# A change to a kernel

A Trainium2 kernel in Tile for eight cores. Each change is traced through the code before it is run; then its result is given, and at the end why.

## The inputs

From the reference program:

~~~python
kernel_name = 'mk_seq_preln_d1_jaxref_r8_f2696e'
_drawn_inputs = setup_float32
def setup_float32(seed: int=0):
    np.random.seed(seed)
    _w = jnp.asarray
    def _L0_attn_setup():
        import jax, jax.numpy as jnp
        import numpy as np
        NUM_HEADS = 16
        HIDDEN = 128
        HEAD = HIDDEN // NUM_HEADS
        key = jax.random.key(0)
        k1, k2 = jax.random.split(key)
        embeddings = jax.random.normal(k1, (4, 256, HIDDEN), dtype=jnp.float32)
        w_qkv = jax.random.normal(k2, (HIDDEN, 3 * HIDDEN), dtype=jnp.float32) * (1.0 / np.sqrt(HIDDEN))
        return {'embeddings': embeddings, 'w_qkv': w_qkv}
    _L0_attn_in = _L0_attn_setup()
    def _L0_ffn_setup():
        import jax, jax.numpy as jnp
        import numpy as np
        EPS = 1e-09
        key = jax.random.key(0)
        k1, k2, k3, k4 = jax.random.split(key, 4)
        B, T, H, D, E = (2, 256, 128, 128, 8)
        x = jax.random.normal(k1, (B, T, H), dtype=jnp.float32)
        gate_w = jax.random.normal(k2, (E, H), dtype=jnp.float32) * 0.02
        gate_up_proj = jax.random.normal(k3, (E, H, 2 * D), dtype=jnp.float32) * 0.02
        down_proj = jax.random.normal(k4, (E, D, H), dtype=jnp.float32) * 0.02
        return {'x': x, 'gate_w': gate_w, 'gate_up_proj': gate_up_proj, 'down_proj': down_proj}
    _L0_ffn_in = _L0_ffn_setup()
    _d = {'L0_attn_embeddings': _L0_attn_in['embeddings'], 'L0_attn_w_qkv': _L0_attn_in['w_qkv'], 'L0_ffn_gate_w': _L0_ffn_in['gate_w'], 'L0_ffn_gate_up_proj': _L0_ffn_in['gate_up_proj'], 'L0_ffn_down_proj': _L0_ffn_in['down_proj']}
    _x0 = _d['L0_attn_embeddings']
    _d['L0_attn_embeddings'] = jax.random.normal(jax.random.fold_in(jax.random.key(0), 1), (16, 512, 128), dtype=_x0.dtype)
    del _x0
    return _d
def setup_float32(seed=0):
    import zlib
    import numpy as np
    out = dict(_drawn_inputs(seed))
    spreads = {}
    factors = {'L0_ffn_gate_w': 8.0, 'L0_ffn_gate_up_proj': 8.0, 'L0_ffn_down_proj': 8.0}
    for name, (base, spread) in spreads.items():
        noise = np.random.default_rng([zlib.crc32(name.encode()), seed]).standard_normal(out[name].shape)
        drawn = base * np.exp(spread * noise) if base else spread * noise
        out[name] = jnp.asarray(drawn.astype(out[name].dtype))
    for name, factor in factors.items():
        out[name] = (out[name] * factor).astype(out[name].dtype)
    return out
def setup_inputs():
    return {k: jnp.asarray(v).astype(jnp.bfloat16) for k, v in setup_float32(0).items()}
~~~

## The kernel

This version passes the check below.

~~~python
import math
import concourse.bass as bass
from concourse import mybir
from concourse.masks import make_identity
F32 = mybir.dt.float32
BF16 = mybir.dt.bfloat16
ACT = mybir.ActivationFunctionType
ALU = mybir.AluOpType
AX = mybir.AxisListType
ENG = mybir.EngineType
NCORE = 8
H = 16
D = 8
HID = 128
NE = 8
SCALE = 1.0 / math.sqrt(128.0)
GROUPS = [list(range(8))]
BLOCKS = [(0, 0, 2), (0, 2, 2), (1, 0, 2), (1, 2, 2)]
def input_shard_spec():
    return {"L0_attn_embeddings": (("core_a", "core_b", "hbm"), None, None)}
def kernel(tc, ins, outs):
    nc = tc.nc
    x_d = ins["L0_attn_embeddings"]
    w_d = ins["L0_attn_w_qkv"]
    gw_d = ins["L0_ffn_gate_w"]
    gu_d = ins["L0_ffn_gate_up_proj"]
    dp_d = ins["L0_ffn_down_proj"]
    out_d = outs[0]
    PSUM = bass.MemoryType.PSUM
    DRAM = bass.MemoryType.DRAM
    with (
        tc.tile_pool(name="const", bufs=1) as cp,
        tc.tile_pool(name="work", bufs=2) as wp,
        tc.tile_pool(name="pt", bufs=5) as pp,
        tc.tile_pool(name="dr", bufs=2, space=DRAM) as drp,
        tc.tile_pool(name="ps_s", bufs=2, space=PSUM) as ps_s,
        tc.tile_pool(name="ps_f", bufs=2, space=PSUM) as ps_f,
        tc.tile_pool(name="ps_o", bufs=1, space=PSUM) as ps_o,
        tc.tile_pool(name="ps_m", bufs=1, space=PSUM) as ps_m,
    ):
        x_sb = cp.tile([128, 2, 4, HID], BF16, name="x_sb")
        xr = x_d.rearrange("b (p t) h -> p b t h", t=4)
        nc.sync.dma_start(out=x_sb[:, 0], in_=xr[:, 0])
        w_sb = cp.tile([128, 384], BF16, name="w_sb")
        nc.scalar.dma_start(out=w_sb[:], in_=w_d[:, :])
        nc.sync.dma_start(out=x_sb[:, 1], in_=xr[:, 1])
        gw_sb = cp.tile([NE, HID], BF16, name="gw_sb")
        nc.sync.dma_start(out=gw_sb[:], in_=gw_d[:, :])
        gu_sb = cp.tile([128, NE, 256], BF16, name="gu_sb")
        nc.sync.dma_start(out=gu_sb[:], in_=gu_d.rearrange("e h q -> h e q"))
        dp_sb = cp.tile([128, NE, HID], BF16, name="dp_sb")
        nc.sync.dma_start(out=dp_sb[:], in_=dp_d.rearrange("e q h -> q e h"))
        epsb = cp.tile([128, 1], F32, name="epsb")
        nc.vector.memset(epsb[:], 1e-5)
        idb = cp.tile([128, 128], BF16, name="idb")
        idf = cp.tile([128, 128], F32, name="idf")
        mask = cp.tile([128, H], F32, name="mask")
        nhalf = cp.tile([128, 8], F32, name="nhalf")
        vaug = cp.tile([128, 2, 4, H, 9], BF16, name="vaug")
        make_identity(nc, idb[:])
        nc.gpsimd.memset(mask[:], 1.0)
        nc.gpsimd.affine_select(
            out=mask[:], in_=mask[:], compare_op=ALU.is_ge, fill=0.0, base=0,
            pattern=[[-8, H]], channel_multiplier=1,
        )
        nc.gpsimd.affine_select(
            out=mask[:], in_=mask[:], compare_op=ALU.is_ge, fill=0.0, base=7,
            pattern=[[8, H]], channel_multiplier=-1,
        )
        nc.gpsimd.memset(nhalf[:], -0.5)
        nc.gpsimd.memset(vaug[:], 1.0)
        make_identity(nc, idf[:])
        kT = [cp.tile([128, 512], BF16, name=f"kT{b}") for b in range(2)]
        qT = [cp.tile([128, 512], BF16, name=f"qT{b}") for b in range(2)]
        qm = [[cp.tile([128, 512], BF16, name=f"qm{b}_{h}") for h in range(H)] for b in range(2)]
        xnT = [cp.tile([128, 512], BF16, name=f"xnT{b}") for b in range(2)]
        gwT = cp.tile([128, NE], F32, name="gwT")
        def ln_stats(src, nt):
            st = wp.tile([128, nt, 6], F32, name=f"st{nt}")
            mv = wp.tile([128, nt, 2], F32, name=f"mv{nt}")
            for t in range(nt):
                nc.vector.bn_stats(st[:, t, :], src[:, t, :])
            for t in range(nt):
                nc.vector.bn_aggr(mv[:, t, :], st[:, t, :])
            return mv
        def ln_rstd_pool(mv, nt):
            rs = wp.tile([128, nt], F32, name=f"rs{nt}")
            nc.gpsimd.tensor_scalar(rs[:], mv[:, :, 1], 1e-5, None, op0=ALU.add)
            nc.gpsimd.tensor_tensor(out=rs[:], in0=rs[:], in1=nhalf[:, :nt], op=ALU.pow)
            return rs
        def ln_rstd_act(mv, nt):
            rs = wp.tile([128, nt], F32, name=f"rs{nt}")
            nc.scalar.activation(rs[:], mv[:, :, 1], ACT.Sqrt, bias=epsb[:])
            nc.vector.reciprocal(rs[:], rs[:])
            return rs
        def ln_apply(xn, src, mv, rs, t):
            nc.vector.tensor_scalar(
                xn, src, mv[:, t, 0:1], rs[:, t : t + 1], op0=ALU.subtract, op1=ALU.mult
            )
        def stage_a(b):
            S = {}
            def stats():
                S["mv"] = ln_stats(x_sb[:, b], 4)
                S["rs"] = ln_rstd_act(S["mv"], 4) if b == 0 else ln_rstd_pool(S["mv"], 4)
                S["xn"] = wp.tile([128, 4, HID], BF16, name="xn")
            def trans():
                for t in range(4):
                    ln_apply(S["xn"][:, t, :], x_sb[:, b, t, :], S["mv"], S["rs"], t)
                tp = ps_m.tile([128, 512], BF16, name="tp", tag="m")
                for t in range(4):
                    nc.tensor.transpose(tp[:, t * 128 : (t + 1) * 128], S["xn"][:, t, :], idb[:])
                nc.vector.tensor_copy(xnT[b][:], tp[:])
            def qk():
                kp = ps_f.tile([128, 512], F32, name="kp", tag="f")
                nc.tensor.matmul(kp[:], w_sb[:, 128:256], xnT[b][:], start=True, stop=True)
                qp = ps_m.tile([128, 512], F32, name="qp", tag="m")
                nc.tensor.matmul(qp[:], w_sb[:, 0:128], xnT[b][:], start=True, stop=True)
                if b == 0:
                    nc.scalar.copy(kT[b][:], kp[:])
                else:
                    nc.vector.tensor_copy(kT[b][:], kp[:])
                nc.vector.tensor_copy(qT[b][:], qp[:])
            def v():
                vp = ps_f.tile([128, 4, H, D], F32, name="vp", tag="f")
                for t in range(4):
                    nc.tensor.matmul(
                        vp[:, t], xnT[b][:, t * 128 : (t + 1) * 128], w_sb[:, 256:384],
                        start=True, stop=True,
                    )
                nc.vector.tensor_copy(vaug[:, b, :, :, 0:8], vp[:])
            return stats, trans, qk, v
        def make_mask(b, h, eng):
            eng.tensor_scalar(
                qm[b][h][:], qT[b][:], mask[:, h : h + 1], 1.0, op0=ALU.mult, op1=ALU.mult
            )
        def attn_slot(blk, i, o_ps):
            b, t0, nt = BLOCKS[blk]
            q0, nq = t0 * 128, nt * 128
            nh = 2 // nt
            heads = [i * nh + j for j in range(nh)]
            s_ps = ps_s.tile([128, nh, 4, nq], F32, name=f"s_ps{nt}", tag="s")
            for j, h in enumerate(heads):
                for kc in range(4):
                    nc.tensor.matmul(
                        s_ps[:, j, kc], kT[b][:, kc * 128 : (kc + 1) * 128],
                        qm[b][h][:, q0 : q0 + nq], start=True, stop=True,
                    )
            p = pp.tile([128, nh, 4, nq], BF16, name=f"p{nt}", tag="p")
            nc.scalar.activation(p[:], s_ps[:], ACT.Exp, scale=SCALE)
            def pv():
                for j, h in enumerate(heads):
                    for qt in range(nt):
                        for kc in range(4):
                            nc.tensor.matmul(
                                o_ps[:, qt, h, :], p[:, j, kc, qt * 128 : (qt + 1) * 128],
                                vaug[:, b, kc, h, :],
                                start=(h == 0 and qt == 0 and kc == 0), stop=(kc == 3),
                                skip_group_check=True,
                            )
            return pv
        class Post:
            def __init__(self, blk, o_ps, last):
                self.b, self.t0, self.nt = BLOCKS[blk]
                self.o_ps, self.last = o_ps, last
                self.tok = self.nt * 128
                self.ne = 2 // self.nt
                self.gu, self.tbs = {}, {}
            def norm(self):
                nt, o_ps = self.nt, self.o_ps
                rec = wp.tile([128, nt, H], F32, name=f"rec{nt}")
                nc.vector.reciprocal(rec[:], o_ps[:, :, :, 8])
                ctx = wp.tile([128, nt, H, D], F32, name=f"ctx{nt}")
                nc.vector.tensor_tensor(
                    out=ctx[:], in0=o_ps[:, :, :, 0:8],
                    in1=rec[:].unsqueeze(3).to_broadcast([128, nt, H, D]), op=ALU.mult,
                )
                self.x1 = wp.tile([128, nt, HID], F32, name=f"x1{nt}", bufs=3)
                nc.vector.tensor_tensor(
                    out=self.x1[:], in0=ctx[:].rearrange("p t h d -> p t (h d)"),
                    in1=x_sb[:, self.b, self.t0 : self.t0 + nt, :], op=ALU.add,
                )
                self.mv = ln_stats(self.x1, nt)
                self.rs = ln_rstd_pool(self.mv, nt)
            def ln2(self):
                nt = self.nt
                h2 = wp.tile([128, nt, HID], F32, name=f"h2{nt}")
                for t in range(nt):
                    ln_apply(h2[:, t, :], self.x1[:, t, :], self.mv, self.rs, t)
                hp = ps_m.tile([128, nt * 128], F32, name=f"hp{nt}", tag="m")
                for t in range(nt):
                    nc.tensor.transpose(hp[:, t * 128 : (t + 1) * 128], h2[:, t, :], idf[:])
                self.h2T32 = wp.tile([128, nt * 128], F32, name=f"h2T32{nt}")
                nc.vector.tensor_copy(self.h2T32[:], hp[:])
                self.h2T = wp.tile([128, nt * 128], BF16, name=f"h2T{nt}")
                nc.vector.tensor_copy(self.h2T[:], self.h2T32[:])
            def logits(self):
                nt = self.nt
                bc = [128, nt, NE]
                lg = ps_m.tile([128, nt, NE], F32, name=f"lg{nt}", tag="m")
                for t in range(nt):
                    nc.tensor.matmul(
                        lg[:, t, :], self.h2T32[:, t * 128 : (t + 1) * 128], gwT[:],
                        start=True, stop=True,
                    )
                mx = wp.tile([128, nt], F32, name=f"mx{nt}")
                nc.vector.tensor_reduce(out=mx[:], in_=lg[:], op=ALU.max, axis=AX.X)
                self.sh = sh = wp.tile(bc, F32, name=f"sh{nt}")
                nc.vector.tensor_tensor(
                    out=sh[:], in0=lg[:], in1=mx[:].unsqueeze(2).to_broadcast(bc), op=ALU.subtract
                )
            def route(self):
                nt = self.nt
                bc = [128, nt, NE]
                pe = wp.tile(bc, F32, name=f"pe{nt}")
                nc.scalar.activation(pe[:], self.sh[:], ACT.Exp)
                sm = wp.tile([128, nt], F32, name=f"sm{nt}")
                nc.vector.tensor_reduce(out=sm[:], in_=pe[:], op=ALU.add, axis=AX.X)
                nc.vector.reciprocal(sm[:], sm[:])
                pn = wp.tile(bc, F32, name=f"pn{nt}")
                nc.vector.tensor_tensor(
                    out=pn[:], in0=pe[:], in1=sm[:].unsqueeze(2).to_broadcast(bc), op=ALU.mult
                )
                top = wp.tile([128, nt, 8], F32, name=f"top{nt}")
                for t in range(nt):
                    nc.vector.max(out=top[:, t, :], in_=pn[:, t, :])
                s2 = wp.tile([128, nt], F32, name=f"s2{nt}")
                nc.vector.scalar_tensor_tensor(
                    out=s2[:], in0=top[:, :, 0], scalar=1e-9, in1=top[:, :, 1],
                    op0=ALU.add, op1=ALU.add,
                )
                nc.vector.reciprocal(s2[:], s2[:])
                nc.vector.memset(top[:, :, 2:8], -1.0)
                rem = wp.tile(bc, F32, name=f"rem{nt}")
                for t in range(nt):
                    nc.vector.match_replace(
                        out=rem[:, t, :], in_to_replace=top[:, t, :],
                        in_values=pn[:, t, :], imm_value=0.0,
                    )
                sel = wp.tile(bc, F32, name=f"sel{nt}")
                nc.vector.tensor_tensor(out=sel[:], in0=pn[:], in1=rem[:], op=ALU.subtract)
                nc.vector.tensor_tensor(
                    out=sel[:], in0=sel[:], in1=s2[:].unsqueeze(2).to_broadcast(bc), op=ALU.mult
                )
                s3 = wp.tile([128, nt], F32, name=f"s3{nt}")
                nc.vector.tensor_reduce(out=s3[:], in_=sel[:], op=ALU.add, axis=AX.X)
                nc.vector.tensor_scalar(s3[:], s3[:], 1e-9, None, op0=ALU.add)
                nc.vector.reciprocal(s3[:], s3[:])
                self.r = wp.tile([128, NE, nt], BF16, name=f"r{nt}")
                nc.vector.scalar_tensor_tensor(
                    out=self.r[:].rearrange("p e t -> p t e"), in0=sel[:], scalar=0.5,
                    in1=s3[:].unsqueeze(2).to_broadcast(bc),
                    op0=ALU.mult, op1=ALU.mult,
                )
                self.c = wp.tile([128, NE, self.tok], BF16, name=f"c{nt}")
            def rbc_dma(self):
                nt = self.nt
                rt = ps_m.tile([NE * nt, 128], BF16, name=f"rt{nt}", tag="m")
                nc.tensor.transpose(rt[:], self.r[:].rearrange("p e t -> p (e t)"), idb[:])
                rts = wp.tile([NE * nt, 128], BF16, name=f"rts{nt}")
                nc.vector.tensor_copy(rts[:], rt[:])
                rd = drp.tile([NE * nt, 128], BF16, name=f"rd{nt}")
                nc.sync.dma_start(out=rd[:], in_=rts[:])
                self.rb = wp.tile([128, NE, self.tok], BF16, name=f"rb{nt}")
                nc.sync.dma_start(
                    out=self.rb[:].rearrange("p e q -> p (e q)"),
                    in_=rd[:].rearrange("a q -> (a q)").unsqueeze(0).to_broadcast([128, NE * self.tok]),
                )
            def rbc_pe(self):
                nt, n = self.nt, 2 * self.ne
                self.rb = []
                per = 4 // self.nt
                for i in range(NE // per):
                    rb = ps_s.tile([128, per, self.tok], F32, name=f"rbp{nt}", tag="s")
                    for e in range(per):
                        for t in range(nt):
                            nc.tensor.matmul(
                                rb[:, e, t * 128 : (t + 1) * 128],
                                self.r[:, i * per + e, t : t + 1].to_broadcast([128, 128]), idb[:],
                                start=True, stop=True,
                            )
                    self.rb += [rb[:, k * n : (k + 1) * n, :] for k in range(per // n)]
            def gu_mm(self, i, w, gu=None):
                ne, tok = self.ne, self.tok
                if w == 0:
                    if gu is None:
                        gu = ps_f.tile([128, 2, ne, tok], F32, name=f"gu{self.nt}", tag="f")[:]
                    self.gu[i] = gu
                for j in range(ne):
                    nc.tensor.matmul(
                        self.gu[i][:, w, j], gu_sb[:, i * ne + j, w * 128 : (w + 1) * 128],
                        self.h2T[:], start=True, stop=True,
                    )
            def glu(self, i):
                ne, tok, gu = self.ne, self.tok, self.gu[i]
                th = wp.tile([128, ne, tok], BF16, name="th", tag="th")
                nc.scalar.activation(th[:], gu[:, 0], ACT.Tanh, scale=0.5)
                ta = wp.tile([128, ne, tok], BF16, name="ta", tag="ta")
                nc.vector.scalar_tensor_tensor(
                    out=ta[:], in0=th[:], scalar=1.0, in1=gu[:, 0], op0=ALU.add, op1=ALU.mult
                )
                if i % 2 == 0:
                    self.tbs[i // 2] = wp.tile([128, 2, ne, tok], BF16, name="tb", tag="tb", bufs=6)
                nc.vector.tensor_tensor(
                    out=self.tbs[i // 2][:, i % 2], in0=ta[:], in1=gu[:, 1], op=ALU.mult
                )
            def group(self, i, gu=None):
                self.gu_mm(i, 0, gu)
                self.gu_mm(i, 1, gu)
                self.glu(i)
            def scale(self, i, eng):
                n = 2 * self.ne
                sl = slice(i * n, (i + 1) * n)
                rb = self.rb[i] if isinstance(self.rb, list) else self.rb[:, sl, :]
                eng.tensor_tensor(
                    out=self.c[:, sl, :], in0=self.tbs[i][:].rearrange("p a e q -> p (a e) q"),
                    in1=rb, op=ALU.mult,
                )
            def down(self):
                for t in range(self.nt):
                    self.down_mm(t)
                self.emit()
            def down_mm(self, t):
                nt = self.nt
                if t == 0:
                    self.dn = ps_m.tile([128, nt, HID], F32, name=f"dn{nt}", tag="m")
                dn = self.dn
                if True:
                    for e in range(NE):
                        nc.tensor.matmul(
                            dn[:, t, :], self.c[:, e, t * 128 : (t + 1) * 128], dp_sb[:, e, :],
                            start=(e == 0), stop=(e == NE - 1),
                        )
            def emit(self):
                nt, dn = self.nt, self.dn
                ob = wp.tile([128, nt * HID], BF16, name=f"ob{nt}")
                nc.vector.tensor_tensor(
                    out=ob[:], in0=self.x1[:].rearrange("p t h -> p (t h)"),
                    in1=dn[:].rearrange("p t h -> p (t h)"), op=ALU.add,
                )
                every = wp.tile([128, NCORE, nt * HID], BF16, name=f"every{nt}")
                with tc.collective(replica_groups=GROUPS, shared_outs=[every[:]], sems=1) as cc:
                    (recv,) = cc.sems
                    inc = cc.remote_dma_broadcast_einops(
                        every[:], ob[:], remote_sem=recv, repeat="R p f -> S p R f"
                    )
                    cc.wait_inc(recv, inc, acquire=[every[:]])
                ov = out_d.rearrange("(r b) (p t) h -> b p r t h", b=2, t=4)
                nc.sync.dma_start(
                    out=ov[self.b, :, :, self.t0 : self.t0 + nt, :],
                    in_=every[:].rearrange("p r (t h) -> p r t h", h=HID),
                )
        a0 = stage_a(0)
        a1 = stage_a(1)
        slots = [(blk, i) for blk in range(len(BLOCKS)) for i in range(8 * BLOCKS[blk][2])]
        pending = []
        sched = {}
        def at(s, f):
            sched.setdefault(s, []).append(f)
        with tc.manual_schedule(engines={ENG.PE, ENG.Activation}):
            for f in a0[:3]:
                f()
            for h in range(3):
                make_mask(0, h, nc.vector)
            for s, (blk, i) in enumerate(slots):
                nt = BLOCKS[blk][2]
                if i == 0:
                    o_ps = ps_o.tile([128, nt, H, 9], F32, name=f"o_ps{nt}", tag="o")
                pv = attn_slot(blk, i, o_ps)
                if s == 0:
                    a0[3]()
                if s < 13:
                    make_mask(0, s + 3, nc.vector)
                if s == 2:
                    gwp = ps_m.tile([128, NE], BF16, name="gwp", tag="m")
                    nc.tensor.transpose(gwp[:], gw_sb[:], idb[0:NE, 0:NE])
                    nc.vector.tensor_copy(gwT[:], gwp[:])
                if s in (3, 5, 7, 9):
                    a1[(s - 3) // 2]()
                if 12 <= s < 28:
                    make_mask(1, s - 12, nc.gpsimd)
                if len(pending) == 2:
                    pending.pop(0)()
                pending.append(pv)
                for f in sched.pop(s, []):
                    f()
                if i == 8 * nt - 1 and blk < len(BLOCKS) - 1:
                    P = Post(blk, o_ps, False)
                    at(s + 2, P.norm)
                    at(s + 6, P.ln2)
                    at(s + 8, P.logits)
                    at(s + 10, P.route)
                    at(s + 14, P.rbc_dma)
                    nu = 4 * nt
                    for g in range(nu):
                        k = s + 8 + (3 * g + 1) // 2
                        at(k, lambda P=P, g=g: P.gu_mm(g, 0))
                        at(k, lambda P=P, g=g: P.gu_mm(g, 1))
                        at(k + 1, lambda P=P, g=g: P.glu(g))
                    for g in range(nu // 2):
                        at(max(s + 20, s + 8 + 3 * g + 4), lambda P=P, g=g: P.scale(g, nc.gpsimd))
                    for t in range(nt):
                        at(s + 26 + t, lambda P=P, t=t: P.down_mm(t))
                    at(s + 26 + nt, P.emit)
            for pv in pending:
                pv()
            for s in sorted(sched):
                for f in sched[s]:
                    f()
            P = Post(len(BLOCKS) - 1, o_ps, True)
            P.norm()
            P.ln2()
            P.logits()
            for g in range(2 * P.nt):
                P.group(g)
            P.route()
            for g in range(2 * P.nt, 4 * P.nt):
                P.group(g)
            P.rbc_pe()
            for g in range(2 * P.nt):
                P.scale(g, nc.vector)
            P.down()
~~~

## The check

Each version is built for the chip and then run in the instruction-level simulator with its race detector on. The run must end, and the outputs must be finite and agree with the reference within bounds. A version can fail by a data race, a semaphore race, a deadlock, NaN or inf, wrong values, a read of memory that it has not written, or a refusal by the build. The simulator fills memory that was never written with NaN and refuses most reads of bytes that still belong to an earlier tile. Tile gives a tile its slot at its first write; tiles of one tag take their slots in the order in which the code first writes them, while other ready work may be reordered; a deadlock over slots is found when the kernel is built. The race detector takes semaphore waits and drains, with what follows from them, as order. Queue order serves between TensorE's matmuls and transposes, except in the row-tile case below; on another engine it does not order a compute instruction's write after an earlier compute instruction's read, whatever the distance. It also counts as data races, when nothing orders them, two engines on one PSUM bank and 32-partition quadrant, reads included; two matmuls from different row tiles of one tiling mode into one bank and quadrant; and two Pool instructions in which different Q7 cores both read or both write the same 16 partitions, the cores being counted from each operand's start partition. A wait on an engine's compute instruction covers its earlier compute instructions. Most reads of SBUF or PSUM bytes last written under another tensor's name are refused, padding included.

## Change 1, to the kernel above

~~~diff
--- before.py
+++ after.py
@@ -15,6 +15,7 @@
 NE = 8
 SCALE = 1.0 / math.sqrt(128.0)
 GROUPS = [list(range(8))]
+F2MAX = 40.0
 BLOCKS = [(0, 0, 2), (0, 2, 2), (1, 0, 2), (1, 2, 2)]
 def input_shard_spec():
     return {"L0_attn_embeddings": (("core_a", "core_b", "hbm"), None, None)}
@@ -50,31 +51,155 @@
         nc.sync.dma_start(out=gu_sb[:], in_=gu_d.rearrange("e h q -> h e q"))
         dp_sb = cp.tile([128, NE, HID], BF16, name="dp_sb")
         nc.sync.dma_start(out=dp_sb[:], in_=dp_d.rearrange("e q h -> q e h"))
+        warm = cp.tile([128, 512], BF16, name="warm")
         epsb = cp.tile([128, 1], F32, name="epsb")
-        nc.vector.memset(epsb[:], 1e-5)
+        thr = cp.tile([1, 1], F32, name="thr")
+        nhalf = cp.tile([128, 8], F32, name="nhalf")
+        vaug = cp.tile([128, 2, 4, H, 9], BF16, name="vaug")
+        vsafe = cp.tile([128, 2, 4, H, 9], BF16, name="vsafe")
         idb = cp.tile([128, 128], BF16, name="idb")
         idf = cp.tile([128, 128], F32, name="idf")
         mask = cp.tile([128, H], F32, name="mask")
-        nhalf = cp.tile([128, 8], F32, name="nhalf")
-        vaug = cp.tile([128, 2, 4, H, 9], BF16, name="vaug")
+        bd = cp.tile([128, H, D], F32, name="bd")
+        xres = cp.tile([128, 2, 4, HID], F32, name="xres")
+        nc.vector.memset(warm[:], 0.0)
+        nc.vector.memset(epsb[:], 1e-5)
+        nc.vector.memset(thr[:], -F2MAX)
+        nc.vector.memset(nhalf[:], -0.5)
+        nc.vector.memset(vaug[:, :, :, :, 8:9], 1.0)
+        def head_select(t, pat):
+            nc.gpsimd.memset(t, 1.0)
+            nc.gpsimd.affine_select(
+                out=t, in_=t, compare_op=ALU.is_ge, fill=0.0, base=0,
+                pattern=[[-8, H]] + pat, channel_multiplier=1,
+            )
+            nc.gpsimd.affine_select(
+                out=t, in_=t, compare_op=ALU.is_ge, fill=0.0, base=7,
+                pattern=[[8, H]] + pat, channel_multiplier=-1,
+            )
+        head_select(mask[:], [])
+        head_select(bd[:], [[0, D]])
         make_identity(nc, idb[:])
-        nc.gpsimd.memset(mask[:], 1.0)
-        nc.gpsimd.affine_select(
-            out=mask[:], in_=mask[:], compare_op=ALU.is_ge, fill=0.0, base=0,
-            pattern=[[-8, H]], channel_multiplier=1,
-        )
-        nc.gpsimd.affine_select(
-            out=mask[:], in_=mask[:], compare_op=ALU.is_ge, fill=0.0, base=7,
-            pattern=[[8, H]], channel_multiplier=-1,
-        )
-        nc.gpsimd.memset(nhalf[:], -0.5)
-        nc.gpsimd.memset(vaug[:], 1.0)
-        make_identity(nc, idf[:])
+        nc.gpsimd.tensor_copy(xres[:, 0], x_sb[:, 0])
+        nc.gpsimd.tensor_copy(xres[:, 1], x_sb[:, 1])
         kT = [cp.tile([128, 512], BF16, name=f"kT{b}") for b in range(2)]
         qT = [cp.tile([128, 512], BF16, name=f"qT{b}") for b in range(2)]
         qm = [[cp.tile([128, 512], BF16, name=f"qm{b}_{h}") for h in range(H)] for b in range(2)]
         xnT = [cp.tile([128, 512], BF16, name=f"xnT{b}") for b in range(2)]
         gwT = cp.tile([128, NE], F32, name="gwT")
+        def warm_pe(n):
+            for _ in range(n):
+                wps = ps_s.tile([128, 512], F32, name="wps", tag="s")
+                nc.tensor.matmul(wps[:], warm[:, 0:128], warm[:], start=True, stop=True)
+        def guard_gram():
+            gp = ps_f.tile([128, 2, 128], F32, name="gp", tag="f")
+            for i in range(2):
+                wi = w_sb[:, i * 128 : (i + 1) * 128]
+                nc.tensor.matmul(gp[:, i], wi, wi, start=True, stop=True)
+            g0 = wp.tile([128, 128], F32, name="g0")
+            nc.scalar.copy(g0[:], gp[:, 0])
+            return gp, g0
+        def guard_norms(gp, g0):
+            g1 = wp.tile([128, 128], F32, name="g1")
+            nc.vector.tensor_tensor(out=g1[:], in0=g0[:], in1=gp[:, 1], op=ALU.mult)
+            g2 = wp.tile([128, 128], F32, name="g2")
+            gr = wp.tile([128, 1], F32, name="gr")
+            nc.vector.scalar_tensor_tensor(
+                out=g2[:], in0=g1[:], scalar=1.0, in1=bd[:].rearrange("p h d -> p (h d)"),
+                op0=ALU.mult, op1=ALU.mult, accum_out=gr[:],
+            )
+            fp = ps_f.tile([1, H], F32, name="fp", tag="f")
+            nc.tensor.matmul(fp[:], gr[:], mask[:], start=True, stop=True)
+            return fp
+        def guard_flag(fp):
+            scr = wp.tile([1, H], F32, name="scr")
+            flag = wp.tile([1, 1], F32, name="flag")
+            nc.scalar.activation(scr[:], fp[:], ACT.Relu, bias=thr[:], accum_out=flag[:])
+            return flag
+        def safe_attention():
+            sp = wp
+            xnTs = cp.tile([128, 2, 512], BF16, name="xnTs")
+            kTs = cp.tile([128, 2, 512], BF16, name="kTs")
+            qTs = cp.tile([128, 2, 512], BF16, name="qTs")
+            att = cp.tile([128, 2, 4, HID], F32, name="att")
+            nc.gpsimd.memset(vsafe[:], 1.0)
+            for b in range(2):
+                for t in range(4):
+                    xt = x_sb[:, b, t, :]
+                    junk = sp.tile([128, HID], F32, name="junk")
+                    xc = sp.tile([128, HID], F32, name="xc")
+                    nm = sp.tile([128, 1], F32, name="nm")
+                    var = sp.tile([128, 1], F32, name="var")
+                    xn = sp.tile([128, HID], BF16, name="xns")
+                    nc.scalar.activation(junk[:], xt, ACT.Copy, scale=-1.0 / HID, accum_out=nm[:])
+                    nc.scalar.activation(xc[:], xt, ACT.Identity, bias=nm[:])
+                    nc.scalar.activation(
+                        junk[:], xc[:], ACT.Square, scale=1.0 / math.sqrt(HID), accum_out=var[:]
+                    )
+                    nc.gpsimd.tensor_scalar(var[:], var[:], 1e-5, None, op0=ALU.add)
+                    nc.gpsimd.tensor_tensor(out=var[:], in0=var[:], in1=nhalf[:, 0:1], op=ALU.pow)
+                    nc.gpsimd.tensor_scalar(xn[:], xc[:], var[:, 0:1], None, op0=ALU.mult)
+                    tp = ps_m.tile([128, 128], BF16, name="tps", tag="m")
+                    nc.tensor.transpose(tp[:], xn[:], idb[:])
+                    nc.scalar.copy(xnTs[:, b, t * 128 : (t + 1) * 128], tp[:])
+                for dst, c0 in ((qTs, 0), (kTs, 128)):
+                    pr = ps_f.tile([128, 512], F32, name="prs", tag="f")
+                    nc.tensor.matmul(
+                        pr[:], w_sb[:, c0 : c0 + 128], xnTs[:, b, :], start=True, stop=True
+                    )
+                    nc.scalar.copy(dst[:, b, :], pr[:])
+                vp = ps_f.tile([128, 4, H, D], F32, name="vps", tag="f")
+                for t in range(4):
+                    nc.tensor.matmul(
+                        vp[:, t], xnTs[:, b, t * 128 : (t + 1) * 128], w_sb[:, 256:384],
+                        start=True, stop=True,
+                    )
+                nc.scalar.copy(vsafe[:, b, :, :, 0:8], vp[:])
+            with tc.For_i(0, H, 1) as h:
+                for b in range(2):
+                    qh = sp.tile([128, 512], BF16, name="qhs")
+                    mh = sp.tile([128, 1], F32, name="mhs")
+                    vh = sp.tile([128, 4, 9], BF16, name="vhs")
+                    oh = sp.tile([128, 4, D], F32, name="ohs")
+                    nc.gpsimd.tensor_copy(mh[:], mask[:, bass.ds(h, 1)])
+                    nc.gpsimd.tensor_copy(vh[:], vsafe[:, b, :, bass.ds(h, 1), :])
+                    nc.gpsimd.tensor_scalar(qh[:], qTs[:, b, :], mh[:, 0:1], None, op0=ALU.mult)
+                    for t in range(4):
+                        s_ps = ps_f.tile([128, 512], F32, name="sps", tag="f")
+                        nc.tensor.matmul(
+                            s_ps[:], qh[:, t * 128 : (t + 1) * 128], kTs[:, b, :],
+                            start=True, stop=True,
+                        )
+                        sc = sp.tile([128, 512], F32, name="scs")
+                        nc.scalar.mul(sc[:], s_ps[:], SCALE)
+                        ng = sp.tile([128, 1], F32, name="ngs")
+                        nc.vector.tensor_reduce(out=ng[:], in_=sc[:], op=ALU.max, axis=AX.X)
+                        nc.vector.tensor_scalar(ng[:], ng[:], -1.0, None, op0=ALU.mult)
+                        p = sp.tile([128, 512], BF16, name="pss")
+                        nc.scalar.activation(p[:], sc[:], ACT.Exp, bias=ng[:])
+                        tp = ps_m.tile([128, 512], BF16, name="tps", tag="m")
+                        for kc in range(4):
+                            ks = slice(kc * 128, (kc + 1) * 128)
+                            nc.tensor.transpose(tp[:, ks], p[:, ks], idb[:])
+                        pT = sp.tile([128, 512], BF16, name="pTs")
+                        nc.scalar.copy(pT[:], tp[:])
+                        op = ps_o.tile([128, 9], F32, name="ops", tag="o")
+                        for kc in range(4):
+                            nc.tensor.matmul(
+                                op[:], pT[:, kc * 128 : (kc + 1) * 128], vh[:, kc, :],
+                                start=(kc == 0), stop=(kc == 3),
+                            )
+                        dr = sp.tile([128, 1], F32, name="drs")
+                        nc.vector.reciprocal(dr[:], op[:, 8:9])
+                        nc.vector.tensor_scalar(
+                            oh[:, t, :], op[:, 0:8], dr[:, 0:1], None, op0=ALU.mult
+                        )
+                    nc.gpsimd.tensor_copy(
+                        att[:, b].rearrange("p t (h d) -> p t h d", d=D)[:, :, bass.ds(h, 1), :],
+                        oh[:].unsqueeze(2),
+                    )
+            nc.gpsimd.tensor_tensor(out=xres[:], in0=xres[:], in1=att[:], op=ALU.add)
+            nc.gpsimd.memset(w_sb[:], 0.0)
         def ln_stats(src, nt):
             st = wp.tile([128, nt, 6], F32, name=f"st{nt}")
             mv = wp.tile([128, nt, 2], F32, name=f"mv{nt}")
@@ -97,41 +222,47 @@
             nc.vector.tensor_scalar(
                 xn, src, mv[:, t, 0:1], rs[:, t : t + 1], op0=ALU.subtract, op1=ALU.mult
             )
-        def stage_a(b):
-            S = {}
-            def stats():
-                S["mv"] = ln_stats(x_sb[:, b], 4)
-                S["rs"] = ln_rstd_act(S["mv"], 4) if b == 0 else ln_rstd_pool(S["mv"], 4)
-                S["xn"] = wp.tile([128, 4, HID], BF16, name="xn")
-            def trans():
+        class StageA:
+            def __init__(self, b):
+                self.b = b
+            def stats(self):
+                self.mv = ln_stats(x_sb[:, self.b], 4)
+            def rstd(self):
+                self.rs = (ln_rstd_act if self.b == 0 else ln_rstd_pool)(self.mv, 4)
+            def apply(self):
+                self.xn = wp.tile([128, 4, HID], BF16, name="xn")
                 for t in range(4):
-                    ln_apply(S["xn"][:, t, :], x_sb[:, b, t, :], S["mv"], S["rs"], t)
+                    ln_apply(self.xn[:, t, :], x_sb[:, self.b, t, :], self.mv, self.rs, t)
+            def trans(self):
                 tp = ps_m.tile([128, 512], BF16, name="tp", tag="m")
                 for t in range(4):
-                    nc.tensor.transpose(tp[:, t * 128 : (t + 1) * 128], S["xn"][:, t, :], idb[:])
-                nc.vector.tensor_copy(xnT[b][:], tp[:])
-            def qk():
-                kp = ps_f.tile([128, 512], F32, name="kp", tag="f")
-                nc.tensor.matmul(kp[:], w_sb[:, 128:256], xnT[b][:], start=True, stop=True)
-                qp = ps_m.tile([128, 512], F32, name="qp", tag="m")
-                nc.tensor.matmul(qp[:], w_sb[:, 0:128], xnT[b][:], start=True, stop=True)
-                if b == 0:
-                    nc.scalar.copy(kT[b][:], kp[:])
-                else:
-                    nc.vector.tensor_copy(kT[b][:], kp[:])
-                nc.vector.tensor_copy(qT[b][:], qp[:])
-            def v():
-                vp = ps_f.tile([128, 4, H, D], F32, name="vp", tag="f")
+                    nc.tensor.transpose(tp[:, t * 128 : (t + 1) * 128], self.xn[:, t, :], idb[:])
+                self.tp = tp
+            def trans_copy(self):
+                nc.vector.tensor_copy(xnT[self.b][:], self.tp[:])
+            def qk(self):
+                b = self.b
+                self.qp = ps_m.tile([128, 512], F32, name="qp", tag="m")
+                nc.tensor.matmul(self.qp[:], w_sb[:, 0:128], xnT[b][:], start=True, stop=True)
+                self.kp = ps_f.tile([128, 512], F32, name="kp", tag="f")
+                nc.tensor.matmul(self.kp[:], w_sb[:, 128:256], xnT[b][:], start=True, stop=True)
+            def q_copy(self, sl):
+                nc.vector.tensor_copy(qT[self.b][:, sl], self.qp[:, sl])
+            def k_copy(self, copy, sl):
+                copy(kT[self.b][:, sl], self.kp[:, sl])
+            def v(self):
+                self.vp = ps_f.tile([128, 4, H, D], F32, name="vp", tag="f")
                 for t in range(4):
                     nc.tensor.matmul(
-                        vp[:, t], xnT[b][:, t * 128 : (t + 1) * 128], w_sb[:, 256:384],
+                        self.vp[:, t], xnT[self.b][:, t * 128 : (t + 1) * 128], w_sb[:, 256:384],
                         start=True, stop=True,
                     )
-                nc.vector.tensor_copy(vaug[:, b, :, :, 0:8], vp[:])
-            return stats, trans, qk, v
-        def make_mask(b, h, eng):
+            def v_copy(self):
+                nc.vector.tensor_copy(vaug[:, self.b, :, :, 0:8], self.vp[:])
+        LO, HI, ALL = slice(0, 256), slice(256, 512), slice(0, 512)
+        def make_mask(b, h, eng, sl):
             eng.tensor_scalar(
-                qm[b][h][:], qT[b][:], mask[:, h : h + 1], 1.0, op0=ALU.mult, op1=ALU.mult
+                qm[b][h][:, sl], qT[b][:, sl], mask[:, h : h + 1], 1.0, op0=ALU.mult, op1=ALU.mult
             )
         def attn_slot(blk, i, o_ps):
             b, t0, nt = BLOCKS[blk]
@@ -177,15 +308,17 @@
                 self.x1 = wp.tile([128, nt, HID], F32, name=f"x1{nt}", bufs=3)
                 nc.vector.tensor_tensor(
                     out=self.x1[:], in0=ctx[:].rearrange("p t h d -> p t (h d)"),
-                    in1=x_sb[:, self.b, self.t0 : self.t0 + nt, :], op=ALU.add,
+                    in1=xres[:, self.b, self.t0 : self.t0 + nt, :], op=ALU.add,
                 )
                 self.mv = ln_stats(self.x1, nt)
                 self.rs = ln_rstd_pool(self.mv, nt)
             def ln2(self):
                 nt = self.nt
-                h2 = wp.tile([128, nt, HID], F32, name=f"h2{nt}")
+                self.h2 = h2 = wp.tile([128, nt, HID], F32, name=f"h2{nt}")
                 for t in range(nt):
                     ln_apply(h2[:, t, :], self.x1[:, t, :], self.mv, self.rs, t)
+            def ln2_t(self):
+                nt, h2 = self.nt, self.h2
                 hp = ps_m.tile([128, nt * 128], F32, name=f"hp{nt}", tag="m")
                 for t in range(nt):
                     nc.tensor.transpose(hp[:, t * 128 : (t + 1) * 128], h2[:, t, :], idf[:])
@@ -349,66 +482,101 @@
                     out=ov[self.b, :, :, self.t0 : self.t0 + nt, :],
                     in_=every[:].rearrange("p r (t h) -> p r t h", h=HID),
                 )
-        a0 = stage_a(0)
-        a1 = stage_a(1)
+        a0, a1 = StageA(0), StageA(1)
+        with tc.manual_schedule():
+            warm_pe(6)
+            gp, g0 = guard_gram()
+            warm_pe(4)
+            a0.stats()
+            a0.rstd()
+            fp = guard_norms(gp, g0)
+            flag = guard_flag(fp)
+            warm_pe(2)
+            a0.apply()
+            a0.trans()
+        unsafe = nc.values_load(
+            flag[:].bitcast(mybir.dt.int32), engines=(ENG.PE, ENG.Activation, ENG.DVE, ENG.Pool, ENG.SP)
+        )
+        with tc.If(unsafe > 0):
+            safe_attention()
         slots = [(blk, i) for blk in range(len(BLOCKS)) for i in range(8 * BLOCKS[blk][2])]
         pending = []
         sched = {}
-        def at(s, f):
-            sched.setdefault(s, []).append(f)
-        with tc.manual_schedule(engines={ENG.PE, ENG.Activation}):
-            for f in a0[:3]:
+        hold = set()
+        def at(s, f, pri=1):
+            sched.setdefault(s, []).append((pri, f))
+        def run_at(s):
+            for _, f in sorted(sched.pop(s, []), key=lambda e: e[0]):
                 f()
-            for h in range(3):
-                make_mask(0, h, nc.vector)
+        def gw():
+            gwp = ps_m.tile([128, NE], BF16, name="gwp", tag="m")
+            nc.tensor.transpose(gwp[:], gw_sb[:], idb[0:NE, 0:NE])
+            nc.vector.tensor_copy(gwT[:], gwp[:])
+        with tc.manual_schedule():
+            a0.trans_copy()
+            a0.qk()
+            a0.k_copy(nc.scalar.copy, LO)
+            a0.k_copy(nc.scalar.copy, HI)
+            a0.q_copy(LO)
+            make_mask(0, 0, nc.vector, LO)
+            make_mask(0, 1, nc.vector, LO)
+            make_identity(nc, idf[:])
+            at(0, lambda: (a0.v(), a0.q_copy(HI), make_mask(0, 2, nc.vector, LO), make_mask(0, 3, nc.vector, LO), a0.v_copy()))
+            for h in range(4, H):
+                at(h - 3, lambda h=h: make_mask(0, h, nc.vector, LO))
+            at(1, a1.stats)
+            at(2, a1.rstd)
+            at(4, a1.apply)
+            at(5, a1.trans)
+            at(6, a1.trans_copy)
+            at(7, a1.qk)
+            at(8, lambda: a1.q_copy(ALL))
+            at(9, lambda: a1.k_copy(nc.vector.tensor_copy, ALL))
+            at(10, a1.v)
+            at(11, a1.v_copy)
+            at(12, gw)
+            for h in range(H):
+                at(3 + h // 2, lambda h=h: make_mask(0, h, nc.gpsimd, HI))
+                at(11 + h, lambda h=h: make_mask(1, h, nc.gpsimd, ALL))
             for s, (blk, i) in enumerate(slots):
                 nt = BLOCKS[blk][2]
                 if i == 0:
                     o_ps = ps_o.tile([128, nt, H, 9], F32, name=f"o_ps{nt}", tag="o")
                 pv = attn_slot(blk, i, o_ps)
-                if s == 0:
-                    a0[3]()
-                if s < 13:
-                    make_mask(0, s + 3, nc.vector)
-                if s == 2:
-                    gwp = ps_m.tile([128, NE], BF16, name="gwp", tag="m")
-                    nc.tensor.transpose(gwp[:], gw_sb[:], idb[0:NE, 0:NE])
-                    nc.vector.tensor_copy(gwT[:], gwp[:])
-                if s in (3, 5, 7, 9):
-                    a1[(s - 3) // 2]()
-                if 12 <= s < 28:
-                    make_mask(1, s - 12, nc.gpsimd)
-                if len(pending) == 2:
+                pending.append(pv)
+                n = 0 if s in hold else 1 if len(pending) < 4 else 2
+                while n and len(pending) > 2:
                     pending.pop(0)()
-                pending.append(pv)
-                for f in sched.pop(s, []):
-                    f()
+                    n -= 1
+                run_at(s)
                 if i == 8 * nt - 1 and blk < len(BLOCKS) - 1:
                     P = Post(blk, o_ps, False)
-                    at(s + 2, P.norm)
+                    hold.update({s + 3, s + 4})
+                    at(s + 2, P.norm, 0)
                     at(s + 6, P.ln2)
-                    at(s + 8, P.logits)
-                    at(s + 10, P.route)
-                    at(s + 14, P.rbc_dma)
+                    at(s + 7, P.ln2_t)
+                    at(s + 9, P.logits)
+                    at(s + 11, P.route)
+                    at(s + 15, P.rbc_dma)
                     nu = 4 * nt
                     for g in range(nu):
-                        k = s + 8 + (3 * g + 1) // 2
+                        k = s + 9 + (3 * g + 1) // 2
                         at(k, lambda P=P, g=g: P.gu_mm(g, 0))
                         at(k, lambda P=P, g=g: P.gu_mm(g, 1))
                         at(k + 1, lambda P=P, g=g: P.glu(g))
                     for g in range(nu // 2):
-                        at(max(s + 20, s + 8 + 3 * g + 4), lambda P=P, g=g: P.scale(g, nc.gpsimd))
+                        at(s + 22 + g, lambda P=P, g=g: P.scale(g, nc.gpsimd))
                     for t in range(nt):
-                        at(s + 26 + t, lambda P=P, t=t: P.down_mm(t))
-                    at(s + 26 + nt, P.emit)
+                        at(s + 27 + t, lambda P=P, t=t: P.down_mm(t))
+                    at(s + 27 + nt, P.emit)
             for pv in pending:
                 pv()
             for s in sorted(sched):
-                for f in sched[s]:
-                    f()
+                run_at(s)
             P = Post(len(BLOCKS) - 1, o_ps, True)
             P.norm()
             P.ln2()
+            P.ln2_t()
             P.logits()
             for g in range(2 * P.nt):
                 P.group(g)
~~~

### Trace

Step 1. Hunks, in order.
- `F2MAX = 40.0` is added.
- The constants hunk adds `warm`, `thr`, `vsafe`, `bd`, `xres` and moves memsets to DVE. It adds `warm_pe` (tag "s"), the guard (`gp`, `fp` in tag "f") and `safe_attention` (tags "f", "m", "o", new SBUF tiles, a `For_i`).
- `stage_a` becomes `StageA`. `trans` (writes `tp`, tag "m") and `trans_copy` (reads it) are now separate. `make_mask` takes a slice.
- `Post.norm` reads `xres`; `ln2` splits off `ln2_t`.
- The main body gains a first scheduled block, `values_load`, `tc.If(unsafe > 0)`, a second scheduled block, a `hold` set and new slot numbers.

Step 2. Is the guard false for the drawn weights? `wi` against itself gives Wᵀ·W, so `gp[:, 0]` and `gp[:, 1]` are the Gram matrices of Wq and Wk. Their product, masked by `bd` and summed over a head, is the squared Frobenius norm of Wq_h·Wk_hᵀ. The weights have variance 1/128, so each Gram diagonal is near 1 and each off-diagonal near 0.09. The sum is about 8 for each of 16 heads. With bias -40, `Relu` gives 0 everywhere, `flag` is 0.0, its int32 bits are 0, and `unsafe > 0` is false. The branch is skipped at run time, but it must still be built.

Step 3. Are the guard's operands legal? `g1` takes one PSUM input and `g0` from SBUF. The `fp` matmul takes F32 `gr` [128,1] and `mask` [128,16] into [1,16]. `thr` is written by DVE. ACT reads `gp[:, 0]` before DVE reads the same bank, since `g1` needs `g0`. These close.

Step 4. PSUM banks: tag "s" is 2 slots of 4096 B, 4 banks; "f" is 2; "o" is 1 (1152 B); "m" is 1. The total is 8 of 8, so "m" and "o" can have one slot each only. `wps` is 2048 B and fits a slot of "s".

Step 5. Are all bytes of the new buffers written? `vaug[:, :, :, :, 8:9]` is set by DVE and `v_copy` writes 0:8, before `pv` of slot 0 is emitted at slot 2. `xres` gets both halves from Pool. `qm[0][h]` LO: heads 0 and 1 before the loop, 2 and 3 at slot 0, head 4 at slot 1, head 15 at slot 12, each before its own slot. HI is written at slots 3 to 10, before slot 16. `qm[1][h]` is written at slots 11 to 26, before slot 32. `gwT` is written at 12 and first used at 24. Closed.

Step 6. Can the new `pending` depth exhaust tag "p" (5 slots)? Slot 2 pops pv0, slot 15 pops pv13, and slot 17 pops pv15 before `norm` (priority 0). Slots 18 and 19 hold. Slot 20 writes p20 with p16 to p19 live: exactly five, p15 having been read at 17. Then two pops at 20 and two at 21 bring the length back to 2. The block ending at 31 repeats this with pv31 at 33. `o_ps` of block 1 is first written by pv16 at slot 20, after `norm` at 17. This holds.

Step 7. Tag "m" in the main loop, one slot. Stage A: `tp` at 5, copied at 6; `qp` at 7, copied at 8; `gwp` at 12. Post of block 0: `hp` 22, `lg` 24, `rt` 30, `dn` 42 and 43, read at 44. Post of block 1: `hp` 38, `lg` 40, `rt` 46. Between 42 and 44 nothing else takes the slot. For block 2, `dn` is at 74 and the last post follows it. No cycle appears here.

Step 8. Tag "f" in the loop: `gu_mm` at 24, 26, 27, 29 and so on, with `glu` one slot later. Two slots suffice. Tag "tb" needs 4 of 6, and scales at 37 to 40 precede the next post's first `tb` at 41. The last `rbc_pe` makes four tiles over two slots; PE waits on DVE scales that need only earlier tiles.

Step 9. Tag "m" around the `If`. The first block ends with
`a0.trans()`
whose `tp = ps_m.tile([128, 512], BF16, name="tp", tag="m")` is written by four PE transposes. That takes the only "m" slot. The reader is `a0.trans_copy()`, the first line of the second scheduled block, after the `If`. So `tp` is live from before the `If` to after it.

Inside the `If`, `safe_attention` does
`tp = ps_m.tile([128, 128], BF16, name="tps", tag="m")`
followed by `nc.tensor.transpose(tp[:], xn[:], idb[:])`, for b=0, t=0, then 7 more times, and again in the `For_i`. The first of these writes needs the "m" slot.

Who frees it? The release of the old `tp` depends on all its accessors, `trans_copy` included. First writes in a tag follow code order, so `tps` comes second and must wait for that release.

Step 10. Can `trans_copy` run ahead of the `If`? Its data are ready after the transposes, and it writes `xnT[0]`, which the branch does not touch. But an `If` is scheduled as one unit, not interleaved with outside work. `trans_copy` stands after it on DVE, in a `manual_schedule` block, and DVE itself takes the branch on `unsafe`. Only hoisting the copy across the control flow would save the slot, and the printed lines show nothing that does so. The condition being false does not help: slots are assigned when the kernel is built, both paths alike.

Step 11. Other tags across the `If`: `gp` and `fp` (tag "f") have their last readers in the first block, "o" is unused before it, and `mv`, `rs`, `xn` have names that the branch does not use. Only `tp` crosses.

Step 12. A lesser doubt: `nc.gpsimd.tensor_copy(vh[:], vsafe[:, b, :, bass.ds(h, 1), :])` pairs [128,4,9] with [128,4,1,9], while the `att` copy uses `oh[:].unsqueeze(2)`. Element counts agree at 36 per partition. Whether the builder insists on equal rank is not shown, and the Trainium skill does not say.

Step 13. Weighing. The numerical guard, the mask order, the pending depth and the tag order within the loop all close. The fault that follows from the code is the single "m" slot: held by `tp` across the `If`, wanted by `tps` within it, and released only by an instruction after it. The forecast is a slot deadlock found at the build. The rank mismatch comes second, as a possible refusal. A pass would need the copy to be moved ahead of the branch.

Verdict before the run: it deadlocks (chance of passing: 25 in 100).

### Result

The version passed the check.

## Why change 1 passed

A near version read memory that it had not written, or went out of bounds:

~~~text
concourse.bass_interp.WorkerFailure: Worker process crashed during simulation: 1 (exit code 1), 2 (exit code 1), 3 (exit code 1), 4 (exit code 1), 5 (exit code 1), 6 (exit code 1), 7 (exit code 1), 8 (exit code 1)
Worker 1 raised RuntimeError: Attempt to read data for psum tensor o_ps2_953 (id: 79) accessed memory that's potentially conflicting with
- o_ps2_647 (line 544, id: 56)
(The other workers' errors are in this exception's `raised`, and on stderr.)
~~~

From that version to this one:

~~~diff
--- before.py
+++ after.py
@@ -545,5 +545,5 @@
                 pv = attn_slot(blk, i, o_ps)
                 pending.append(pv)
-                n = 0 if s in hold else 1 if len(pending) < 5 else 2
+                n = 0 if s in hold else 1 if len(pending) < 4 else 2
                 while n and len(pending) > 2:
                     pending.pop(0)()
~~~

The most fragile place is `P.norm`, set by `at(s + 2, P.norm, 0)`. It reads all of `o_ps`, so the last `pv` of its block must already be issued. Here `n = 0 if s in hold else 1 if len(pending) < 4 else 2` does that. After the hold at slots 18 and 19, `pending` reaches 5 at slot 20 and two pops leave 3. At slot 21 it is 4, and two pops leave 2. Slot 33 therefore pops pv31, then `run_at(33)` runs `norm`.

With `< 5`, slot 21 pops only one and leaves 3, and every later slot up to 33 keeps 3. Slot 33 pops pv30, and `norm` of block 1 is issued with head 15 unwritten under the new tile. Its bytes still carry block 0's data. The message says so: a read of `o_ps2_953` meets `o_ps2_647`, likely the tiles of blocks 1 and 0. Block 0 escapes because no hold precedes slot 17, where the length is still 2. The deciding rule is the check's: most reads of SBUF or PSUM bytes last written under another tensor's name are refused.

The slot of `tp` evidently came free for `tps`; likely `a0.trans_copy()`, ready without the branch, was placed ahead of the `If`.

On a chip. No chip run of this version is shown, and a pass in the simulator leaves that open.

The trace in hindsight. Step 10 failed: "Only hoisting the copy across the control flow would save the slot, and the printed lines show nothing that does so." It took the text order of `a0.trans_copy()` and the `If` as binding. The check itself says that other ready work may be reordered. An `If` scheduled as one unit bars outside work from its middle, but does not bar ready work from going before it. The copy needs only `tp` and writes `xnT[0]`, which the branch never touches. Step 9's claim that `tp` is live until after the `If` likely fell with it, though its order of first writes stands, and step 13 ranked an uncertain deadlock first.

Step 6's counts recount correctly: two pops at 20, two at 21, pv31 at 33. It framed the risk as slots of tag "p", though, and never asked what `norm` would read if the queue stayed at 3, which is the real hazard here. The rank doubt of step 12 did not lead to a refusal: the passing version contains that copy.

To carry over. When a deferred-work queue is held back and later drained, count its length to the next consumer with a fixed slot, and check that it has returned to the length that the slot assumes. A tile live across an `If` is a deadlock only if its reader cannot be scheduled ahead of the branch.
